# A change to a kernel

A Trainium2 kernel in raw Bass. Each change is traced through the code before it is run; then its result is given, and at the end why.

## The inputs

The reference program's inputs, by name, type and shape:

~~~text
x: float32 [1250, 512]
src: int32 [20000]
dst: int32 [20000]
L0_gnn_W_self: float32 [512, 512]
L0_gnn_W_neigh: float32 [512, 512]
L0_gnn_b: float32 [512]
L0_mix_w_qkv: float32 [512, 1536]
L0_mix_w_proj: float32 [512, 512]
L0_mix_b_proj: float32 [512]
L0_ffn_w_gate: float32 [1408, 512]
L0_ffn_w_up: float32 [1408, 512]
L0_ffn_w_down: float32 [512, 1408]
~~~

## The kernel

This version passes the check below. Parts that the changes do not touch are left out, as marked.

~~~python
from contextlib import ExitStack
import concourse.bass as bass
from concourse import mybir
F32 = mybir.dt.float32
F32R = mybir.dt.float32r
F16 = mybir.dt.float16
I32 = mybir.dt.int32
ALU = mybir.AluOpType
ACT = mybir.ActivationFunctionType
AX_X = mybir.AxisListType.X
P = 128
N = 1250
D = 512
KC = D // P
NT = (N + P - 1) // P
ROWS = [min(P, N - i * P) for i in range(NT)]
CHUNKS = [(0, 512), (512, 1024), (1024, N)]
CH = len(CHUNKS)
TILES_PER_CHUNK = 512 // P
HEAD = 64
EDGES = 20000
COLS = 2
UK = 125
UNIT = COLS * UK
STEP = 2
ROUND = 2
RING = ROUND * STEP
UNITS = EDGES // UNIT
SRC_W = NT * P
FFN = 1408
FT = FFN // P
UNITS_W = 3 * FT
HIGH_BITS = 12
LN_EPS = 1e-5
Q_EPS = 1e-5
Z_EPS = 1e-6
NORM_EPS = 1e-12
SLOPE = 0.01
BIG = 999.0
PASSES = [(0, 0), (0, 1), (1, 0)]
def gnn_mix_ffn_kernel(nc, x, src, dst, W_self, W_neigh, b, w_qkv, w_proj, b_proj, w_gate, w_up, w_down, out):
    ctx = ExitStack()
    with ctx:
        arena = 16512
        def at(name, shape, dt, offset):
            return nc.alloc_sbuf_tensor_at(name, shape, dt, offset=arena + offset)
        def sem(name):
            return ctx.enter_context(nc.semaphore(name))
        x_sb = at("x_sb", [P, NT, D], F32, 0)
        XT = 20480
        xnT = [at("xnT_h", [P, KC, N], F32R, XT), at("xnT_l", [P, KC, N], F32R, XT + 20000)]
        wdT = [[None] * FT, [None] * FT]
        WB = 60544
        raw_w = at("raw_w", [P, 2, KC, D], F32, WB)
        WS = WB + 16384
# ... lines 56 to 70 left out
        WT = WB + 2 * 55008
# ... lines 72 to 115 left out
        ps = ctx.enter_context(nc.psum_tensor("ps", [P, 8, 512], F32))
# ... lines 117 to 142 left out
        att_done, y_ready = sem("att_done"), sem("y_ready")
        yt_done, yh_ready, yl_ready = sem("yt_done"), sem("yh_ready"), sem("yl_ready")
        mix_done, mix_added = sem("mix_done"), sem("mix_added")
        p_done, ph_ready, p_ready = sem("p_done"), sem("ph_ready"), sem("p_ready")
        s_done, s_ready = sem("s_done"), sem("s_ready")
        gnn_const = sem("gnn_const")
        hot_free = sem("hot_free")
        hot_ready = sem("hot_ready")
        a_done = sem("a_done")
        a_copied, deg_ready = sem("a_copied"), sem("deg_ready")
        at_done, ah_ready, a_ready = sem("at_done"), sem("ah_ready"), sem("a_ready")
        msg_done, g_read, h_ready, ss_ready, nrm_ready = (sem("msg_done"), sem("g_read"), sem("h_ready"),
                                                         sem("ss_ready"), sem("nrm_ready"))
        st2_ready, sd2_ready, rs2_ready, xn2_ready = (sem("st2_ready"), sem("sd2_ready"), sem("rs2_ready"),
                                                     sem("xn2_ready"))
        t2_done, t2h_ready, xn2T_ready = sem("t2_done"), sem("t2h_ready"), sem("xn2T_ready")
        f_in = [sem(f"f_in{s}") for s in range(3)]
        qa_ready, q_ready = sem("qa_ready"), sem("q_ready")
        ft_done, fh_ready, fw_ready = sem("ft_done"), sem("fh_ready"), sem("fw_ready")
        gu_done, silu_ready, hid_ready, hh_ready, hl_ready = (sem("gu_done"), sem("silu_ready"), sem("hid_ready"),
                                                             sem("hh_ready"), sem("hl_ready"))
        ffn1_done = sem("ffn1_done")
        down_done, y_final = sem("down_done"), sem("y_final")
        out_done = sem("out_done")
        dve_step, act_step, pool_step = sem("dve_step"), sem("act_step"), sem("pool_step")
        LEAD = 2
        X_LOADS = [(0, 2), (2, 6), (6, NT - 1), (NT - 1, NT)]
        STAT_GROUPS = [(0, 2), (2, 6), (6, NT)]
        K_, V_, Q_, PROJ_, NEIGH_, SELF_ = range(6)
        W_BLOCKS = [w_qkv[:, D:2 * D], w_qkv[:, 2 * D:3 * D], w_qkv[:, 0:D], w_proj, W_neigh, W_self]
        def w_of(block, q):
            return w_hl[block % 3][q]
        T_BANK, K_BANK, V_BANK, ACC_BANK = 0, 2, 4, 6
        ATT_BANK = 4
        A_BANK, AT_BANK = 5, 3
        PE_GU = 2
        def cols(i):
            return slice(i * P, i * P + ROWS[i])
        def counts_ps(width):
            return ps[:, A_BANK:A_BANK + 3, :].rearrange("p b n -> p (b n)")[:, 0:width]
        def msg_bank(d):
            return 2 - d % 2
        def next_weight(j, c):
            if j == 0:
                return LEAD if c == 1 else None
            return 2 * j + c + LEAD if c < 2 else None
        def mid_weight(j, c):
            return LEAD + 1 if (j, c) == (1, 0) else None
        def weight_bank(u):
            return AT_BANK + u if u < LEAD else T_BANK + u % 2
        POOL_NORMS = NT - 2
        SPLIT_EARLY = 2 * FT + 1
        EARLY_QUANT = (6, 7)
        DEG = N
        AT_GROUPS = [(0, 4), (4, 8), (8, NT)]
        def head_rows(i, width):
            bank = ATT_BANK + 2 * (i % 2)
            return ps[0:ROWS[i], bank:bank + 2, :].rearrange("p b (h n) -> p (b h) n", h=2)[:, :, 0:width]
        def normed_rows(eng, d):
            r = ROWS[d]
            s = d % 2
            eng.wait_ge(rs2_ready, d + 1)
            if d >= 2:
                eng.wait_ge(t2_done, d - 1)
            eng.tensor_scalar(xn[0:r, s], x_sb[0:r, d, :], mv2[0:r, s, 0:1], col[0:r, 10 + s:11 + s],
                              ALU.subtract, ALU.mult).then_inc(xn2_ready, 1)
        def ffn_weight(u):
            if u < 2 * FT:
                w = (w_gate, w_up)[u % 2]
                return w[(u // 2) * P:(u // 2 + 1) * P, :].rearrange("p (k n) -> p k n", k=KC)
            j = u - 2 * FT
            return w_down.rearrange("(c p) f -> p c f", p=P)[:, :, j * P:(j + 1) * P]
        def gu_T(u, q):
            return guT0[u][q] if u < 2 else guT[u % 4][q]
        def ffn_weight_T(u, q):
            if u < 2 * FT:
                return gu_T(u, q)[:, :, :]
            return wdT[q][u - 2 * FT][:, :].rearrange("p (c n) -> p c n", c=KC)
        ATT_LAG, YT_LAG = 5, 7
        MIX_LAG = CH * KC
        def unit_of(i, offset, u):
            return nc.s_assert_within(i * RING + offset + u, 0, UNITS - 1, skip_runtime_bounds_check_because=
                                      "a window's first unit is at least 0 and its last at most the last unit")
        def load_start(eng, d):
            return eng.value_load(wreg[0:1, 0, d:d + 1], min_val=0, max_val=UNITS // STEP * NT)
        def load_end(eng, d):
            return eng.value_load(wreg[0:1, 2, d:d + 1], min_val=0, max_val=2 * UNITS // STEP * NT)
        def counts_have_low(starts, d):
            return starts[d + 1] - starts[d] > (2 ** HIGH_BITS - 1) // (RING * UNIT)
        DOWN_A = 6
        block = ctx.enter_context(nc.Block())
        @block.sync
        def _(sp):
            def load_x(g):
                i0, i1 = X_LOADS[g]
                if i1 < NT:
                    sp.dma_start(x_sb[:, i0:i1, :], x[i0 * P:i1 * P, :].rearrange("(i p) n -> p i n", p=P)
                                 ).then_inc(x_in[g], 16)
                else:
                    sp.dma_start(x_sb[0:ROWS[-1], i0, :], x[i0 * P:N, :]).then_inc(x_in[g], 16)
            def load_w(blk):
                sp.dma_start(raw_w[:, blk % 2], W_BLOCKS[blk].rearrange("(k p) n -> p k n", p=P)
                             ).then_inc(raw_in[blk % 2], 16)
# ... lines 246 to 270 left out
        def _(pool):
            steps = [0]
            def step(ins):
                steps[0] += 1
                ins.then_inc(pool_step, 1)
                pool.wait_ge(pool_step, steps[0])
            step(pool.iota(ident[:, :], pattern=[[1, P]], base=0, channel_multiplier=-1,
                           allow_small_or_imprecise_dtypes=True))
            pool.tensor_scalar(ident[:, :], ident[:, :], 0.0, None, ALU.is_equal).then_inc(consts, 1)
            pool.memset(vx[:, :, :, P:P + 2], 1.0).then_inc(consts, 1)
            step(pool.iota(prefix[:, :], pattern=[[1, NT + 1]], base=0, channel_multiplier=-1,
                           allow_small_or_imprecise_dtypes=True))
            pool.tensor_scalar(prefix[:, :], prefix[:, :], 0.0, None, ALU.is_gt).then_inc(consts, 1)
            pool.iota(thr[:, :], pattern=[[0, 1]], base=0, channel_multiplier=P,
                      allow_small_or_imprecise_dtypes=True).then_inc(consts, 1)
# ... lines 286 to 289 left out
            def w_low(blk):
                pool.wait_ge(wh_ready, blk + 1)
                pool.tensor_tensor(w_of(blk, 1)[:, :, :], raw_w[:, blk % 2], w_of(blk, 0)[:, :, :].bitcast(F32),
                                   ALU.subtract).then_inc(w_ready, 1)
            w_low(Q_)
            pool.wait_ge(bias_in, 32)
# ... lines 296 to 309 left out
            pool.memset(src_hot[:, :, N:SRC_W], 1.0).then_inc(gnn_const, 1)
            def quant_diff(u):
                pool.wait_ge(qa_ready, u + 1)
                if u >= 2:
                    pool.wait_ge(ft_done, u - 1)
                pool.tensor_tensor(q_f[:, u % 2], q_f[:, u % 2], raw_f[:, u % 3], ALU.subtract).then_inc(q_ready, 1)
            for s in range(3, NT + 1):
                if s - 3 < POOL_NORMS:
                    normed_rows(pool, s - 3)
                if s in EARLY_QUANT:
                    quant_diff(EARLY_QUANT.index(s))
            for u in range(LEAD, 2 * LEAD):
                quant_diff(u)
            for j in range(FT):
                for c, (c0, c1) in enumerate(CHUNKS):
                    g = j * CH + c
                    pool.wait_ge(hh_ready, g + 1)
                    pool.tensor_tensor(hT[1][:, j, c0:c1], act_f[g % 3][:, 0:c1 - c0],
                                       hT[0][:, j, c0:c1].bitcast(F32), ALU.subtract).then_inc(hl_ready, 1)
                    for u in (mid_weight(j, c), next_weight(j, c)):
                        if u is not None and u < SPLIT_EARLY:
                            quant_diff(u + LEAD)
            for u in range(SPLIT_EARLY + LEAD, UNITS_W):
                quant_diff(u)
        @block.scalar
        def _(act):
            def w_high(blk):
                act.wait_ge(raw_in[blk % 2], 16 * (blk // 2 + 1))
                if blk >= 3:
                    act.wait_ge(w_used, blk - 2)
                act.activation(w_of(blk, 0)[:, :, :], raw_w[:, blk % 2], ACT.Copy).then_inc(wh_ready, 1)
            def std(g):
                i0, i1 = STAT_GROUPS[g]
                act.wait_ge(stat_done, g + 1)
                act.activation(rstd[:, i0:i1], mv[:, i0:i1, 1], ACT.Sqrt, bias=eps_c[:, 0:1]).then_inc(std_done, 1)
            def high_T(i, done, dest, ready):
                act.wait_ge(done, i + 1)
                act.activation(dest[0][:, :, cols(i)], ps[:, T_BANK + i % 2, :].rearrange(
                    "p (k n) -> p k n", k=KC)[:, :, 0:ROWS[i]], ACT.Copy).then_inc(ready, 1)
            def k_exp(i):
                r = ROWS[i]
                act.wait_ge(k_done, i + 1)
                if i >= 2:
                    act.wait_ge(kf_ready, i - 1)
                act.activation(ex[0:r, i % 2], ps[0:r, K_BANK + i % 2, :], ACT.Exp).then_inc(ek_ready, 1)
            def v_copy(i):
                r = ROWS[i]
                act.wait_ge(v_done, i + 1)
                if i == 0:
                    act.wait_ge(consts, 2)
                if i >= 2:
                    act.wait_ge(acc_done, i - 1)
                act.activation(vx[0:r, i % 2, :, 0:P],
                               ps[0:r, V_BANK + i % 2, :].rearrange("p (h n) -> p h n", h=KC),
                               ACT.Copy).then_inc(v_ready, 1)
            act.wait_ge(eps_set, 1)
            act.activation(col[:, 12:13], eps_c[:, 0:1], ACT.Sqrt)
# ... lines 367 to 382 left out
            for s in range(NT + YT_LAG):
                if s < CH * KC:
# ... lines 385 to 388 left out
                    act.activation(ex[:, s % 2, 0:c1 - c0], ps[:, K_BANK + s % 2, 0:c1 - c0],
                                   ACT.Exp).then_inc(ek_ready, 1)
                if s == CH * KC:
                    w_high(SELF_)
                if s >= YT_LAG:
                    high_T(s - YT_LAG, yt_done, yT, yh_ready)
            for i in range(NT):
                r = ROWS[i]
                act.wait_ge(p_done, i + 1)
                act.activation(pn[0][0:r, i, :], ps[0:r, V_BANK + i % 2, :], ACT.Copy).then_inc(ph_ready, 1)
            def counts_copy(d):
                act.wait_ge(a_done, d + 1)
                if d >= 1:
                    act.wait_ge(at_done, 3 * d)
                    act.wait_ge(deg_ready, d)
                act.activation(cnt_sb[:, 0:DEG + 1], counts_ps(DEG + 1), ACT.Copy).then_inc(a_copied, 1)
            def counts_high(d, n):
                b0, b1 = AT_GROUPS[n]
                act.wait_ge(at_done, 3 * d + n + 1)
                act.activation(cnt[0][:, b0:b1, :], ps[:, AT_BANK + (3 * d + n) % 2, 0:(b1 - b0) * P].rearrange(
                    "p (k n) -> p k n", k=b1 - b0), ACT.Copy).then_inc(ah_ready, 1)
            def normed_high_T(d):
                act.wait_ge(t2_done, d + 1)
                act.activation(xnT[0][:, :, cols(d)], ps[:, T_BANK, :].rearrange(
                    "p (k n) -> p k n", k=KC)[:, :, 0:ROWS[d]], ACT.Copy).then_inc(t2h_ready, 1)
            def norm_of(d):
                r = ROWS[d]
                act.wait_ge(h_ready, d + 1)
                act.activation(junk[0:r, :], kf[0:r, d % 2], ACT.Square, accum_out=col[0:r, d % 2:d % 2 + 1]
                               ).then_inc(act_step, 1)
                act.wait_ge(act_step, d + 1)
                act.activation(col[0:r, 2 + d % 2:3 + d % 2], col[0:r, d % 2:d % 2 + 1], ACT.Sqrt).then_inc(ss_ready, 1)
            def std2(d):
                r = ROWS[d]
                act.wait_ge(st2_ready, d + 1)
                act.activation(col[0:r, 4 + d % 2:5 + d % 2], mv2[0:r, d % 2, 1:2], ACT.Sqrt, bias=eps_c[0:r, 0:1]
                               ).then_inc(sd2_ready, 1)
            for s in range(NT + 1):
                if s >= 2:
                    norm_of(s - 2)
                if s >= 1:
                    counts_high(s - 1, 2)
                if s < NT:
                    counts_copy(s)
                    counts_high(s, 0)
                    counts_high(s, 1)
                if s >= 2:
                    std2(s - 2)
                if s >= 3:
                    normed_high_T(s - 3)
            def weight_high(u):
                act.wait_ge(ft_done, u + 1)
                if u < 2 * FT and u >= 6:
                    act.wait_ge(gu_done, 2 * CH * ((u - 4) // 2) + 2 * CH)
                if u == 2 * FT + 1:
                    act.wait_ge(ffn1_done, 1)
                act.activation(ffn_weight_T(u, 0), ps[:, weight_bank(u), :].rearrange("p (k n) -> p k n", k=KC),
                               ACT.Copy).then_inc(fh_ready, 1)
            for u in range(LEAD):
                weight_high(u)
            norm_of(NT - 1)
            std2(NT - 1)
            normed_high_T(NT - 2)
            for j in range(FT):
                for c, (c0, c1) in enumerate(CHUNKS):
                    g = j * CH + c
                    w = c1 - c0
                    act.wait_ge(gu_done, 2 * g + 1)
                    if g >= 3:
                        act.wait_ge(hl_ready, g - 2)
                    act.activation(act_f[g % 3][:, 0:w], ps[:, PE_GU + c, 0:w], ACT.Silu).then_inc(silu_ready, 1)
                    if g == 0:
                        normed_high_T(NT - 1)
                    if mid_weight(j, c) is not None:
                        weight_high(mid_weight(j, c))
                    act.wait_ge(hid_ready, g + 1)
                    act.activation(hT[0][:, j, c0:c1], act_f[g % 3][:, 0:w], ACT.Copy).then_inc(hh_ready, 1)
                    u = next_weight(j, c)
                    if u is not None and u < SPLIT_EARLY:
                        weight_high(u)
            for u in range(SPLIT_EARLY, UNITS_W):
                weight_high(u)
        @block.vector
        def _(dve):
            steps = [0]
            def step(ins):
                steps[0] += 1
                ins.then_inc(dve_step, 1)
                dve.wait_ge(dve_step, steps[0])
            step(dve.memset(mv[:, :, :], 1.0))
            dve.memset(eps_c[:, :], LN_EPS).then_inc(eps_set, 1)
            def stats_of(g):
                for i in range(*STAT_GROUPS[g]):
                    r = ROWS[i]
                    for n, (i0, i1) in enumerate(X_LOADS):
                        if i == i0:
                            dve.wait_ge(x_in[n], 16)
                    step(dve.bn_stats(stats[0:r, i % 2, :], x_sb[0:r, i, :]))
                    last = dve.bn_aggr(mv[0:r, i, :], stats[0:r, i % 2, :])
                last.then_inc(stat_done, 1)
            def one_over_std(g):
                i0, i1 = STAT_GROUPS[g]
                dve.wait_ge(std_done, g + 1)
                step(dve.reciprocal(rstd[:, i0:i1], rstd[:, i0:i1]))
            def layer_norm(i):
                r = ROWS[i]
                if i >= 2:
                    dve.wait_ge(t_done, i - 1)
                dve.tensor_scalar(xn[0:r, i % 2], x_sb[0:r, i, :], mv[0:r, i, 0:1], rstd[0:r, i:i + 1],
                                  ALU.subtract, ALU.mult).then_inc(xn_ready, 1)
            def k_feature(i):
                r = ROWS[i]
                dve.wait_ge(ek_ready, i + 1)
                step(dve.tensor_scalar(ex[0:r, i % 2], ex[0:r, i % 2], 1.0, None, ALU.min))
                if i >= 2:
                    dve.wait_ge(acc_done, i - 1)
                dve.scalar_tensor_tensor(out=kf[0:r, i % 2], in0=ps[0:r, K_BANK + i % 2, :], scalar=0.0,
                                         in1=ex[0:r, i % 2], op0=ALU.max, op1=ALU.add).then_inc(kf_ready, 1)
            def low_T(i, high_done, dest, ready):
                dve.wait_ge(high_done, i + 1)
                dve.tensor_tensor(dest[1][:, :, cols(i)], ps[:, T_BANK + i % 2, :].rearrange(
                    "p (k n) -> p k n", k=KC)[:, :, 0:ROWS[i]], dest[0][:, :, cols(i)].bitcast(F32),
                    ALU.subtract).then_inc(ready, 1)
            stats_of(0)
            one_over_std(0)
# ... lines 514 to 517 left out
            for blk in (K_, V_):
                dve.wait_ge(wh_ready, blk + 1)
                dve.tensor_tensor(w_of(blk, 1)[:, :, :], raw_w[:, blk], w_of(blk, 0)[:, :, :].bitcast(F32),
                                  ALU.subtract).then_inc(wkv_ready, 1)
            stats_of(1)
            one_over_std(1)
# ... lines 524 to 540 left out
            for h in range(2):
                part = slice(HEAD * h, HEAD * h + HEAD)
                dve.tensor_copy(kvb[part, :, part], acc[part, :, part])
                dve.tensor_copy(kvb[part, :, P + h:P + h + 1], acc[part, :, P:P + 1]).then_inc(kvb_ready, 1)
            dve.wait_ge(e_t, 1)
            dve.tensor_copy(edge[0:UK, :, :, :].rearrange("p a k m -> p (a k m)"),
# ... lines 547 to 568 left out
            def windows_out():
                dve.wait_ge(e_row, 1)
                step(dve.tensor_copy(wrow[0:1, :, :], ps[0:1, V_BANK, 0:48].rearrange("p (a n) -> p a n", a=3)))
                dve.tensor_copy(wreg[0:1, 0, 0:NT + 1], wrow[0:1, 0, 0:NT + 1])
                dve.scalar_tensor_tensor(out=wreg[0:1, 1, 0:NT], in0=wrow[0:1, 0, 0:NT], scalar=-float(RING),
                                         in1=wrow[0:1, 1, 0:NT], op0=ALU.mult, op1=ALU.add)
                dve.scalar_tensor_tensor(out=wreg[0:1, 2, 0:NT], in0=wrow[0:1, 0, 0:NT], scalar=float(ROUND),
                                         in1=wrow[0:1, 2, 0:NT], op0=ALU.mult, op1=ALU.add).then_inc(e_reg, 1)
            windows_out()
            def q_feature(g):
                c0, c1 = CHUNKS[g // KC]
                w = c1 - c0
                dve.wait_ge(ek_ready, NT + g + 1)
                step(dve.tensor_scalar(ex[:, g % 2, 0:w], ex[:, g % 2, 0:w], 1.0, None, ALU.min))
                dve.scalar_tensor_tensor(out=qfT[:, g % KC, c0:c1], in0=ps[:, K_BANK + g % 2, 0:w], scalar=0.0,
                                         in1=ex[:, g % 2, 0:w], op0=ALU.max, op1=ALU.add).then_inc(qf_ready, 1)
            def divide(i):
                r = ROWS[i]
                dve.wait_ge(att_done, i + 1)
                step(dve.tensor_scalar(rz[0:r, i % 2], head_rows(i, P + 2)[:, :, P:P + 2], Z_EPS, None, ALU.add))
                step(dve.reciprocal(rz[0:r, i % 2], rz[0:r, i % 2]))
                if i >= 2:
                    dve.wait_ge(yt_done, i - 1)
                dve.tensor_tensor(xn[0:r, i % 2].rearrange("p (c h n) -> p c h n", c=KC, h=2),
                                  head_rows(i, P).rearrange("p c (h n) -> p c h n", h=2),
                                  rz[0:r, i % 2].unsqueeze(3).to_broadcast([r, KC, 2, HEAD]),
                                  ALU.mult).then_inc(y_ready, 1)
            def add_mix(i):
                r = ROWS[i]
                if i == 0:
                    dve.wait_ge(xb_ready, NT)
                dve.wait_ge(mix_done, i + 1)
                dve.tensor_tensor(x_sb[0:r, i, :], ps[0:r, K_BANK + i % 2, :], x_sb[0:r, i, :],
                                  ALU.add).then_inc(mix_added, 1)
# ... lines 603 to 617 left out
            for i in range(NT):
                r = ROWS[i]
                dve.wait_ge(ph_ready, i + 1)
                dve.tensor_tensor(pn[1][0:r, i, :], ps[0:r, V_BANK + i % 2, :], pn[0][0:r, i, :].bitcast(F32),
                                  ALU.subtract).then_inc(p_ready, 1)
                dve.wait_ge(s_done, i + 1)
                dve.tensor_tensor(self_sb[0:r, i, :], ps[0:r, T_BANK + i % 2, :], b_bc[0:r, :],
# ... lines 625 to 627 left out
            def unit_rows(d, i, u):
                m = unit_of(i, offsets[d], u)
                slots = slice(u * COLS, (u + 1) * COLS)
                dve.wait_ge(hot_free, i * RING + (u + 1))
                dve.tensor_tensor(dst_hot[0:UK, slots, :],
                                  iota[0:UK, d * P:(d + 1) * P].unsqueeze(1).to_broadcast([UK, COLS, P]),
                                  edge[0:UK, 1, :, bass.ds(m, 1)].to_broadcast([UK, COLS, P]), ALU.is_equal)
                for k in range(COLS):
                    last = dve.tensor_scalar(src_hot[0:UK, u * COLS + k, 0:N], iota[0:UK, 0:N],
                                             edge[0:UK, 0, k, bass.ds(m, 1)], None, ALU.is_equal)
                last.then_inc(hot_ready, 1)
            def hot_rows(d):
                with dve.Fori(starts[d], starts[d + 1]) as i:
                    for u in range(STEP):
                        unit_rows(d, i, u)
                    with dve.If(i * ROUND + 1 < ends[d]):
                        for u in range(STEP, RING):
                            unit_rows(d, i, u)
                    with dve.Else():
                        dve.wait_ge(hot_free, i * RING + RING)
                        dve.memset(pad[:, 0:1], 0.0).then_inc(hot_ready, STEP)
            def degree(d):
                dve.wait_ge(a_copied, d + 1)
                step(dve.tensor_scalar(col[:, 6:7], cnt_sb[:, DEG:DEG + 1], 1.0, None, ALU.max))
                dve.reciprocal(rdeg[:, d:d + 1], col[:, 6:7]).then_inc(deg_ready, 1)
            def counts_low(d, groups):
                with dve.If(counts_have_low(starts, d)):
                    for n in groups:
                        b0, b1 = AT_GROUPS[n]
                        dve.wait_ge(ah_ready, 3 * d + n + 1)
                        dve.tensor_tensor(cnt[1][:, b0:b1, :],
                                          ps[:, AT_BANK + (3 * d + n) % 2, 0:(b1 - b0) * P].rearrange(
                                              "p (k n) -> p k n", k=b1 - b0),
                                          cnt[0][:, b0:b1, :].bitcast(F32), ALU.subtract).then_inc(a_ready, 1)
                with dve.Else():
                    dve.wait_ge(ah_ready, 3 * d + groups[-1] + 1)
                    dve.sem_inc(a_ready, len(groups))
            def normed_low_T(d):
                dve.wait_ge(t2h_ready, d + 1)
                dve.tensor_tensor(xnT[1][:, :, cols(d)], ps[:, T_BANK, :].rearrange(
                    "p (k n) -> p k n", k=KC)[:, :, 0:ROWS[d]], xnT[0][:, :, cols(d)].bitcast(F32),
                    ALU.subtract).then_inc(xn2T_ready, 1)
            def hidden_node(d):
                r = ROWS[d]
                s = d % 2
                dve.wait_ge(msg_done, d + 1)
                dve.wait_ge(deg_ready, d + 1)
                dve.scalar_tensor_tensor(out=kf[0:r, s], in0=ps[0:r, msg_bank(d), :], scalar=rdeg[0:r, d:d + 1],
                                         in1=self_sb[0:r, d, :], op0=ALU.mult, op1=ALU.add).then_inc(g_read, 1)
                dve.wait_ge(g_read, d + 1)
                dve.scalar_tensor_tensor(out=kf[0:r, s], in0=kf[0:r, s], scalar=SLOPE, in1=kf[0:r, s],
                                         op0=ALU.mult, op1=ALU.max).then_inc(h_ready, 1)
            def add_normed(d):
                r = ROWS[d]
                s = d % 2
                dve.wait_ge(h_ready, d + 1)
                dve.wait_ge(ss_ready, d + 1)
                step(dve.tensor_scalar(col[0:r, 8:9], col[0:r, 2 + s:3 + s], NORM_EPS, None, ALU.max))
                step(dve.reciprocal(col[0:r, 9:10], col[0:r, 8:9]))
                step(dve.scalar_tensor_tensor(out=x_sb[0:r, d, :], in0=kf[0:r, s], scalar=col[0:r, 9:10],
                                              in1=x_sb[0:r, d, :], op0=ALU.mult, op1=ALU.add))
                step(dve.bn_stats(stats[0:r, s, :], x_sb[0:r, d, :]))
                dve.bn_aggr(mv2[0:r, s, :], stats[0:r, s, :]).then_inc(st2_ready, 1)
            def layer_norm2(d):
                r = ROWS[d]
                s = d % 2
                dve.wait_ge(st2_ready, d + 1)
                dve.wait_ge(sd2_ready, d + 1)
                dve.reciprocal(col[0:r, 10 + s:11 + s], col[0:r, 4 + s:5 + s]).then_inc(rs2_ready, 1)
                if d >= POOL_NORMS:
                    normed_rows(dve, d)
            def quantize(u):
                s = u % 3
                m = u % 2
                dve.wait_ge(f_in[s], 16 * (u // 3 + 1))
                step(dve.tensor_reduce(scal[:, m, 0, :], raw_f[:, s], AX_X, ALU.add, apply_absolute_value=True))
                step(dve.tensor_scalar(scal[:, m, 0, :], scal[:, m, 0, :], 1.0 / P, Q_EPS, ALU.mult, ALU.add))
                dve.tensor_scalar(scal[:, m, 1, :], scal[:, m, 0, :], 0.5, None, ALU.mult)
                step(dve.tensor_scalar(scal[:, m, 2, :], scal[:, m, 0, :], -0.5, None, ALU.mult))
                if u >= 2:
                    dve.wait_ge(ft_done, u - 1)
                for c in range(KC):
                    dve.tensor_scalar(q_f[:, m, c, :], raw_f[:, s, c, :], scal[:, m, 1, c:c + 1],
                                      scal[:, m, 0, c:c + 1], ALU.is_gt, ALU.mult)
                for c in range(KC):
                    last = dve.tensor_scalar(raw_f[:, s, c, :], raw_f[:, s, c, :], scal[:, m, 2, c:c + 1],
                                             scal[:, m, 0, c:c + 1], ALU.is_lt, ALU.mult)
                last.then_inc(qa_ready, 1)
            def weight_low(u):
                dve.wait_ge(fh_ready, u + 1)
                dve.tensor_tensor(ffn_weight_T(u, 1), ps[:, weight_bank(u), :].rearrange("p (k n) -> p k n", k=KC),
                                  ffn_weight_T(u, 0).bitcast(F32), ALU.subtract).then_inc(fw_ready, 1)
            for s in range(NT + 1):
                if s < NT:
                    hot_rows(s)
                if s >= 1:
                    counts_low(s - 1, (0, 1))
                    degree(s - 1)
                if s >= 2:
                    hidden_node(s - 2)
                if s >= 4:
                    normed_low_T(s - 4)
                if s >= 3:
                    layer_norm2(s - 3)
                if s >= 1:
                    counts_low(s - 1, (2,))
                if s >= 2:
                    add_normed(s - 2)
                if s in EARLY_QUANT:
                    quantize(EARLY_QUANT.index(s))
            for u in range(LEAD):
                weight_low(u)
            normed_low_T(NT - 3)
            hidden_node(NT - 1)
            layer_norm2(NT - 2)
            add_normed(NT - 1)
            layer_norm2(NT - 1)
            normed_low_T(NT - 2)
            quantize(LEAD)
            for j in range(FT):
                for c, (c0, c1) in enumerate(CHUNKS):
                    g = j * CH + c
                    w = c1 - c0
                    u = mid_weight(j, c)
                    if u is not None:
                        weight_low(u)
                        quantize(u + LEAD)
                    dve.wait_ge(gu_done, 2 * g + 2)
                    dve.wait_ge(silu_ready, g + 1)
                    dve.tensor_tensor(act_f[g % 3][:, 0:w], ps[:, PE_GU + CH + c, 0:w], act_f[g % 3][:, 0:w],
                                      ALU.mult).then_inc(hid_ready, 1)
                    if g == 0:
                        normed_low_T(NT - 1)
                        quantize(LEAD + 1)
                    u = next_weight(j, c)
                    if u is not None and u < SPLIT_EARLY:
                        weight_low(u)
                        quantize(u + LEAD)
            for u in range(SPLIT_EARLY, UNITS_W):
                weight_low(u)
                if u + LEAD < UNITS_W:
                    quantize(u + LEAD)
            for i in range(NT):
                r = ROWS[i]
                bank = PE_GU + i % DOWN_A
                dve.wait_ge(down_done, i + 1)
                dve.tensor_tensor(x_sb[0:r, i, :], ps[0:r, bank, :], x_sb[0:r, i, :], ALU.add).then_inc(y_final, 1)
        @block.tensor
        def _(pe):
            def transposes(i, source, bank):
                r = ROWS[i]
                for k in range(KC):
                    last = pe.transpose(ps[:, bank, k * P:k * P + r], source[0:r, k * P:(k + 1) * P], ident[0:r, 0:r])
                return last
            def product(out_, pairs):
                n = 0
                for lhs, rhs in pairs:
                    for ql, qr in PASSES:
                        last = pe.matmul(out_, lhs(ql), rhs(qr), start=(n == 0), stop=(n == 3 * len(pairs) - 1))
                        n += 1
                return last
            def node_rows(i, blk, bank, left=xnT):
                return product(ps[0:ROWS[i], bank, :],
                               [(lambda q, k=k: left[q][:, k, cols(i)], lambda q, k=k: w_of(blk, q)[:, k, :])
                                for k in range(KC)])
            def kv_accumulate(i):
                r = ROWS[i]
                pe.wait_ge(kf_ready, i + 1)
                pe.wait_ge(v_ready, i + 1)
                for pr in range(KC):
                    last = pe.matmul(ps[:, ACC_BANK + pr // 2, 256 * (pr % 2):256 * (pr % 2) + P + 2],
                                     kf[0:r, i % 2, pr * P:(pr + 1) * P], vx[0:r, i % 2, pr, :],
                                     start=(i == 0 and pr % 2 == 0), stop=(i == NT - 1 and pr % 2 == 1), skip_group_check=True)
                last.then_inc(acc_done, 1)
            pe.wait_ge(consts, 1)
            for s in range(NT + 3):
# ... lines 804 to 817 left out
                if s < NT:
                    pe.wait_ge(xn_ready, s + 1)
                    if s >= 2:
                        pe.wait_ge(xnT_ready, s - 1)
                    transposes(s, xn[:, s % 2, :], T_BANK + s % 2).then_inc(t_done, 1)
                if s >= 3:
                    kv_accumulate(s - 3)
# ... lines 825 to 839 left out
            def window_rows():
                pe.wait_ge(e_win, 1)
                pe.wait_ge(e_copied, 1)
                pe.matmul(ps[0:1, V_BANK, 0:NT + 1], wcol[:, 7:8], prefix[:, :], start=True, stop=False,
                          skip_group_check=True)
                pe.matmul(ps[0:1, V_BANK, 32:32 + NT], wcol[:, 5:6], ident[0:NT, 0:NT], start=False, stop=False,
                          skip_group_check=True)
                pe.matmul(ps[0:1, V_BANK, 16:16 + NT], wcol[:, 3:4], ident[0:NT, 0:NT], start=False, stop=True,
                          skip_group_check=True).then_inc(e_row, 1)
            def q_rows(g):
                c0, c1 = CHUNKS[g // KC]
                c = g % KC
                if g >= 2:
                    pe.wait_ge(qf_ready, g - 1)
                product(ps[:, K_BANK + g % 2, 0:c1 - c0],
                        [(lambda q, k=k: w_of(Q_, q)[:, k, c * P:(c + 1) * P], lambda q, k=k: xnT[q][:, k, c0:c1])
                         for k in range(KC)]).then_inc(q_done, 1)
            def attend(i):
                pe.wait_ge(qf_ready, KC * (i // TILES_PER_CHUNK + 1))
                if i == 0:
                    pe.wait_ge(kvb_ready, 2)
                    pe.wait_ge(e_reg, 1)
                if i >= 2:
                    pe.wait_ge(y_ready, i - 1)
                for c in range(KC):
                    last = pe.matmul(head_rows(i, P + 2)[:, c, :], qfT[:, c, cols(i)], kvb[:, c, :],
                                     start=(c % 2 == 0), stop=(c % 2 == 1), skip_group_check=True)
                last.then_inc(att_done, 1)
            pe.wait_ge(w_ready, Q_ - 1)
            for s in range(NT + MIX_LAG):
# ... lines 870 to 875 left out
                if YT_LAG <= s < NT + YT_LAG:
                    i = s - YT_LAG
                    pe.wait_ge(y_ready, i + 1)
                    if i >= 2:
                        pe.wait_ge(yl_ready, i - 1)
                    transposes(i, xn[:, i % 2, :], T_BANK + i % 2).then_inc(yt_done, 1)
                if s == CH * KC:
                    pe.wait_ge(q_done, CH * KC)
                    pe.sem_inc(w_used, 1)
                    pe.wait_ge(w_ready, PROJ_ - 1)
                    pe.wait_ge(qf_ready, CH * KC)
                if s >= MIX_LAG:
                    i = s - MIX_LAG
# ... lines 889 to 897 left out
            for i in range(NT):
# ... lines 899 to 903 left out
                ends.append(load_end(pe, i))
                node_rows(i, SELF_, T_BANK + i % 2).then_inc(s_done, 1)
            pe.wait_ge(s_done, NT)
            pe.sem_inc(w_used, 2)
            starts.append(load_start(pe, NT))
            def count_unit(i, u):
                pe.wait_ge(hot_ready, i * RING + (u + 1))
                for k in range(u * COLS, (u + 1) * COLS):
                    for n0 in (0, 512, 1024):
                        n1 = min(n0 + 512, N + 2)
                        hot = pe.matmul(ps[:, A_BANK + n0 // 512, 0:n1 - n0], dst_hot[0:UK, k, :],
                                        src_hot[0:UK, k, n0:n1], start=False, stop=False, skip_group_check=True)
                hot.then_inc(hot_free, 1)
            def count_edges(d):
                if d == 0:
                    pe.wait_ge(gnn_const, 3)
                    pe.wait_ge(p_ready, NT)
                    pe.sem_inc(hot_free, RING)
                else:
                    pe.wait_ge(a_copied, d)
                for bank in range(3):
                    pe.matmul(ps[:, A_BANK + bank, :], zero16[:, 0:P], zero16[:, :], start=True, stop=False,
                              skip_group_check=True)
                with pe.Fori(starts[d], starts[d + 1]) as i:
                    for u in range(STEP):
                        count_unit(i, u)
                    with pe.If(i * ROUND + 1 < ends[d]):
                        for u in range(STEP, RING):
                            count_unit(i, u)
                    with pe.Else():
                        pe.wait_ge(hot_ready, i * RING + RING)
                        pe.matmul(ps[:, A_BANK, 0:2], zero16[:, 0:P], zero16[:, 0:2], start=False, stop=False,
                                  skip_group_check=True).then_inc(hot_free, STEP)
                for bank in range(3):
                    last = pe.matmul(ps[:, A_BANK + bank, 0:2], zero16[:, 0:P], zero16[:, 0:2], start=False, stop=True,
                                     skip_group_check=True)
                last.then_inc(a_done, 1)
            def counts_T(d, n):
                b0, b1 = AT_GROUPS[n]
                pe.wait_ge(a_copied, d + 1)
                if 3 * d + n == 0:
                    pe.wait_ge(mix_added, NT)
                elif 3 * d + n >= 2:
                    pe.wait_ge(a_ready, 3 * d + n - 1)
                for s in range(b0, b1):
                    last = pe.transpose(ps[0:ROWS[s], AT_BANK + (3 * d + n) % 2, (s - b0) * P:(s - b0 + 1) * P],
                                        cnt_sb[:, s * P:s * P + ROWS[s]], ident[:, :])
                last.then_inc(at_done, 1)
            def messages(d):
                def add(s, ql, qr, start=False):
                    pe.matmul(ps[0:ROWS[d], msg_bank(d), :], cnt[ql][0:ROWS[s], s, 0:ROWS[d]],
                              pn[qr][0:ROWS[s], s, :], start=start, stop=False, skip_group_check=True)
                if d == 0:
                    pe.wait_ge(mix_added, NT)
                elif d == 1:
                    pe.wait_ge(s_ready, NT)
                else:
                    pe.wait_ge(g_read, d - 1)
                for s in range(NT):
                    for n in range(len(AT_GROUPS)):
                        if s == AT_GROUPS[n][0]:
                            pe.wait_ge(a_ready, 3 * d + n + 1)
                    for qr in (0, 1):
                        add(s, 0, qr, start=(s == 0 and qr == 0))
                with pe.If(counts_have_low(starts, d)):
                    for s in range(NT):
                        add(s, 1, 0)
                pe.matmul(ps[:, msg_bank(d), 0:2], zero16[:, 0:P], zero16[:, 0:2], start=False, stop=True,
                          skip_group_check=True).then_inc(msg_done, 1)
            def normed_T(d):
                pe.wait_ge(xn2_ready, d + 1)
                if d == 0:
                    pe.wait_ge(s_ready, NT)
                else:
                    pe.wait_ge(xn2T_ready, d)
                transposes(d, xn[:, d % 2, :], T_BANK).then_inc(t2_done, 1)
            for s in range(NT + 1):
                if s < NT:
                    count_edges(s)
                if s >= 1:
                    counts_T(s - 1, 2)
                    messages(s - 1)
                if s < NT:
                    counts_T(s, 0)
                    counts_T(s, 1)
                if s >= 3:
                    normed_T(s - 3)
            def weight_T(u):
                pe.wait_ge(q_ready, u + 1)
                if u == LEAD:
                    pe.wait_ge(xn2T_ready, NT)
                elif u == LEAD + 1:
                    pe.wait_ge(g_read, NT)
                elif u > LEAD + 1:
                    pe.wait_ge(fw_ready, u - 1)
                for k in range(KC):
                    last = pe.transpose(ps[:, weight_bank(u), k * P:(k + 1) * P], q_f[:, u % 2, k, :], ident[:, :])
                last.then_inc(ft_done, 1)
            def gate_up(j, c):
                c0, c1 = CHUNKS[c]
                g = j * CH + c
                for part in range(2):
                    pe.wait_ge(fw_ready, 2 * j + part + 1)
                    if part == 0 and j > 0:
                        pe.wait_ge(hid_ready, g - CH + 1)
                    elif part == 0:
                        pe.wait_ge(xn2T_ready, min(NT, TILES_PER_CHUNK * (c + 1)))
                        if c == 0:
                            pe.wait_ge(g_read, NT - 1)
                        else:
                            pe.wait_ge(fw_ready, c)
                    last = product(ps[:, PE_GU + part * CH + c, 0:c1 - c0],
                                   [(lambda q, k=k: gu_T(2 * j + part, q)[:, k, :],
                                     lambda q, k=k: xnT[q][:, k, c0:c1]) for k in range(KC)])
                    last.then_inc(gu_done, 1)
                    if part == 0 and mid_weight(j, c) is not None:
                        weight_T(mid_weight(j, c))
            for u in range(LEAD):
                weight_T(u)
            for j in range(FT):
                for c in range(CH):
                    gate_up(j, c)
                    if j == 0 and c < 2:
                        normed_T(NT - 2 + c)
                    u = next_weight(j, c)
                    if u is not None:
                        weight_T(u)
            pe.wait_ge(gu_done, 2 * CH * FT)
            pe.sem_inc(ffn1_done, 1)
            def down(i, j):
                for n, (ql, qr) in enumerate(PASSES):
                    last = pe.matmul(ps[0:ROWS[i], PE_GU + i % DOWN_A, :], hT[ql][:, j, cols(i)], wdT[qr][j][:, :],
                                     start=(j == 0 and n == 0), stop=(j == FT - 1 and n == 2))
                if j == FT - 1:
                    last.then_inc(down_done, 1)
            for j in range(FT):
                pe.wait_ge(fw_ready, 2 * FT + j + 1)
                pe.wait_ge(hl_ready, CH * (j + 1))
                for i in range(DOWN_A):
                    if j == 0:
                        pe.wait_ge(hid_ready, CH * (FT - 1) + i % CH + 1)
                    down(i, j)
                if 2 * FT + j + LEAD < UNITS_W:
                    weight_T(2 * FT + j + LEAD)
            for i in range(DOWN_A, NT):
                pe.wait_ge(y_final, i - DOWN_A + 1)
                for j in range(FT):
                    down(i, j)
_INS = ['x', 'src', 'dst', 'L0_gnn_W_self', 'L0_gnn_W_neigh', 'L0_gnn_b', 'L0_mix_w_qkv', 'L0_mix_w_proj',
        'L0_mix_b_proj', 'L0_ffn_w_gate', 'L0_ffn_w_up', 'L0_ffn_w_down']
def kernel(**inputs):
# ... lines 1055 to 1060 left out
    for name in _INS:
        a = _np.ascontiguousarray(inputs[name])
        arrays[f"in_{name}"] = a
        args.append(nc.dram_tensor(f"in_{name}", a.shape, _mybir.dt.from_np(a.dtype), kind="ExternalInput").ap())
    args.append(nc.dram_tensor("out_0", (N, D), _mybir.dt.float32, kind="ExternalOutput").ap())
# ... lines 1066 to 1069 left out
~~~

## The check

Each version is built for the chip and then run in the instruction-level simulator with its race detector on. The run must end, and the outputs must be finite and agree with the reference within bounds. A version can fail by a data race, a semaphore race, a deadlock, NaN or inf, wrong values, a read of memory that it has not written, or a refusal by the build. The simulator fills memory that was never written with NaN and refuses most reads of bytes that still belong to an earlier tile.

## Change 1, to the kernel above

~~~diff
--- before.py
+++ after.py
@@ -184,12 +184,13 @@
             return 2 - d % 2
         def next_weight(j, c):
             if j == 0:
-                return LEAD if c == 1 else None
+                return LEAD + c - 1 if c >= 1 else None
             return 2 * j + c + LEAD if c < 2 else None
-        def mid_weight(j, c):
-            return LEAD + 1 if (j, c) == (1, 0) else None
+        def split_beside(j, c):
+            u = next_weight(j, c)
+            return u if u is not None and u < SPLIT_EARLY else None
         def weight_bank(u):
-            return AT_BANK + u if u < LEAD else T_BANK + u % 2
+            return A_BANK + 1 + u if u < LEAD else T_BANK + u % 2
         POOL_NORMS = NT - 2
         SPLIT_EARLY = 2 * FT + 1
         EARLY_QUANT = (6, 7)
@@ -326,9 +327,8 @@
                     pool.wait_ge(hh_ready, g + 1)
                     pool.tensor_tensor(hT[1][:, j, c0:c1], act_f[g % 3][:, 0:c1 - c0],
                                        hT[0][:, j, c0:c1].bitcast(F32), ALU.subtract).then_inc(hl_ready, 1)
-                    for u in (mid_weight(j, c), next_weight(j, c)):
-                        if u is not None and u < SPLIT_EARLY:
-                            quant_diff(u + LEAD)
+                    if split_beside(j, c) is not None:
+                        quant_diff(split_beside(j, c) + LEAD)
             for u in range(SPLIT_EARLY + LEAD, UNITS_W):
                 quant_diff(u)
         @block.scalar
@@ -423,6 +423,14 @@
                 act.wait_ge(st2_ready, d + 1)
                 act.activation(col[0:r, 4 + d % 2:5 + d % 2], mv2[0:r, d % 2, 1:2], ACT.Sqrt, bias=eps_c[0:r, 0:1]
                                ).then_inc(sd2_ready, 1)
+            def weight_high(u):
+                act.wait_ge(ft_done, u + 1)
+                if u < 2 * FT and u >= 6:
+                    act.wait_ge(gu_done, 2 * CH * ((u - 4) // 2) + 2 * CH)
+                if u == 2 * FT + 1:
+                    act.wait_ge(ffn1_done, 1)
+                act.activation(ffn_weight_T(u, 0), ps[:, weight_bank(u), :].rearrange("p (k n) -> p k n", k=KC),
+                               ACT.Copy).then_inc(fh_ready, 1)
             for s in range(NT + 1):
                 if s >= 2:
                     norm_of(s - 2)
@@ -436,16 +444,9 @@
                     std2(s - 2)
                 if s >= 3:
                     normed_high_T(s - 3)
-            def weight_high(u):
-                act.wait_ge(ft_done, u + 1)
-                if u < 2 * FT and u >= 6:
-                    act.wait_ge(gu_done, 2 * CH * ((u - 4) // 2) + 2 * CH)
-                if u == 2 * FT + 1:
-                    act.wait_ge(ffn1_done, 1)
-                act.activation(ffn_weight_T(u, 0), ps[:, weight_bank(u), :].rearrange("p (k n) -> p k n", k=KC),
-                               ACT.Copy).then_inc(fh_ready, 1)
-            for u in range(LEAD):
-                weight_high(u)
+                if s == NT - 1:
+                    for u in range(LEAD):
+                        weight_high(u)
             norm_of(NT - 1)
             std2(NT - 1)
             normed_high_T(NT - 2)
@@ -459,13 +460,10 @@
                     act.activation(act_f[g % 3][:, 0:w], ps[:, PE_GU + c, 0:w], ACT.Silu).then_inc(silu_ready, 1)
                     if g == 0:
                         normed_high_T(NT - 1)
-                    if mid_weight(j, c) is not None:
-                        weight_high(mid_weight(j, c))
                     act.wait_ge(hid_ready, g + 1)
                     act.activation(hT[0][:, j, c0:c1], act_f[g % 3][:, 0:w], ACT.Copy).then_inc(hh_ready, 1)
-                    u = next_weight(j, c)
-                    if u is not None and u < SPLIT_EARLY:
-                        weight_high(u)
+                    if split_beside(j, c) is not None:
+                        weight_high(split_beside(j, c))
             for u in range(SPLIT_EARLY, UNITS_W):
                 weight_high(u)
         @block.vector
@@ -725,6 +723,9 @@
                     degree(s - 1)
                 if s >= 2:
                     hidden_node(s - 2)
+                if s == NT:
+                    for u in range(LEAD):
+                        weight_low(u)
                 if s >= 4:
                     normed_low_T(s - 4)
                 if s >= 3:
@@ -735,32 +736,26 @@
                     add_normed(s - 2)
                 if s in EARLY_QUANT:
                     quantize(EARLY_QUANT.index(s))
-            for u in range(LEAD):
-                weight_low(u)
-            normed_low_T(NT - 3)
+            quantize(LEAD)
             hidden_node(NT - 1)
             layer_norm2(NT - 2)
+            normed_low_T(NT - 3)
             add_normed(NT - 1)
             layer_norm2(NT - 1)
             normed_low_T(NT - 2)
-            quantize(LEAD)
+            quantize(LEAD + 1)
             for j in range(FT):
                 for c, (c0, c1) in enumerate(CHUNKS):
                     g = j * CH + c
                     w = c1 - c0
-                    u = mid_weight(j, c)
-                    if u is not None:
-                        weight_low(u)
-                        quantize(u + LEAD)
                     dve.wait_ge(gu_done, 2 * g + 2)
                     dve.wait_ge(silu_ready, g + 1)
                     dve.tensor_tensor(act_f[g % 3][:, 0:w], ps[:, PE_GU + CH + c, 0:w], act_f[g % 3][:, 0:w],
                                       ALU.mult).then_inc(hid_ready, 1)
                     if g == 0:
                         normed_low_T(NT - 1)
-                        quantize(LEAD + 1)
-                    u = next_weight(j, c)
-                    if u is not None and u < SPLIT_EARLY:
+                    u = split_beside(j, c)
+                    if u is not None:
                         weight_low(u)
                         quantize(u + LEAD)
             for u in range(SPLIT_EARLY, UNITS_W):
@@ -977,17 +972,6 @@
                 else:
                     pe.wait_ge(xn2T_ready, d)
                 transposes(d, xn[:, d % 2, :], T_BANK).then_inc(t2_done, 1)
-            for s in range(NT + 1):
-                if s < NT:
-                    count_edges(s)
-                if s >= 1:
-                    counts_T(s - 1, 2)
-                    messages(s - 1)
-                if s < NT:
-                    counts_T(s, 0)
-                    counts_T(s, 1)
-                if s >= 3:
-                    normed_T(s - 3)
             def weight_T(u):
                 pe.wait_ge(q_ready, u + 1)
                 if u == LEAD:
@@ -999,6 +983,21 @@
                 for k in range(KC):
                     last = pe.transpose(ps[:, weight_bank(u), k * P:(k + 1) * P], q_f[:, u % 2, k, :], ident[:, :])
                 last.then_inc(ft_done, 1)
+            for s in range(NT + 1):
+                if s < NT:
+                    count_edges(s)
+                if s >= 1:
+                    counts_T(s - 1, 2)
+                    messages(s - 1)
+                if s < NT:
+                    counts_T(s, 0)
+                    counts_T(s, 1)
+                if 3 <= s < NT:
+                    normed_T(s - 3)
+                if s == NT - 1:
+                    pe.wait_ge(a_copied, NT)
+                    for u in range(LEAD):
+                        weight_T(u)
             def gate_up(j, c):
                 c0, c1 = CHUNKS[c]
                 g = j * CH + c
@@ -1016,10 +1015,8 @@
                                    [(lambda q, k=k: gu_T(2 * j + part, q)[:, k, :],
                                      lambda q, k=k: xnT[q][:, k, c0:c1]) for k in range(KC)])
                     last.then_inc(gu_done, 1)
-                    if part == 0 and mid_weight(j, c) is not None:
-                        weight_T(mid_weight(j, c))
-            for u in range(LEAD):
-                weight_T(u)
+                    if part == 0 and g == 0:
+                        normed_T(NT - 3)
             for j in range(FT):
                 for c in range(CH):
                     gate_up(j, c)
~~~

### Trace

1. The hunks, in order.
 - Helpers: `next_weight(0, c)` gives 2 at c=1 and 3 at c=2. `mid_weight` goes and `split_beside` comes. `weight_bank(0..1)` moves from banks 3, 4 to 6, 7.
 - Pool: `quant_diff(split_beside + LEAD)` follows the low split wherever `split_beside` is not None (`q_f`, `q_ready`).
 - ACT: `weight_high` is defined earlier, and units 0, 1 run at the end of s=9 (`ft_done`, `fh_ready`). In the FFN loop the mid call goes.
 - DVE: `weight_low(0..1)` moves into s=10 after `hidden_node(8)`. The tail order becomes `quantize(2)`, `hidden_node(9)`, `layer_norm2(8)`, `normed_low_T(7)`, `add_normed(9)`, `layer_norm2(9)`, `normed_low_T(8)`, `quantize(3)`.
 - PE: `normed_T(s-3)` stops at d=6. `weight_T(0..1)` follows it at s=9 behind `a_copied >= NT`. `normed_T(7)` runs after part 0 of `gate_up(0,0)`.

2. Banks 6 and 7 for units 0, 1. Here NT=10, `A_BANK` = 5, and counting uses 5 to 7. Does `weight_T(0)` overwrite counts still being read? `pe.wait_ge(a_copied, NT)` means ACT has completed `counts_copy(9)`, the last reader. The next PE writes there are gate_up part 1, c=1 and c=2. Part 1 of the first gate_up waits `fw_ready, 2`, so both low splits have finished with banks 6 and 7. Closed by that line.

3. Banks 3 and 4. The old `fw_ready, c` waits in `gate_up` guarded unit 0, 1 weights there. Now the last readers are the splits of counts groups 28 and 29 (d=9). `messages(9)` waits `a_ready` up to 30. Each `a_ready` increment follows either the low split or, in the Else, `dve.wait_ge(ah_ready, ...)`, hence the ACT copy. PE passes these before gate_up. Bank 2 was last used by `messages(8)`, and `g_read, NT - 1` = 9 covers its reader. Bank 5 is covered by `a_copied`.

4. Does moving the weights to s=9 deadlock? ACT at s=9 runs `normed_high_T(6)`, then waits `ft_done` 1, 2. PE at s=9 reaches `weight_T(0)` after `counts_T(9,1)` (`a_ready` 27, from DVE s=9) and `normed_T(6)`. The latter needs `xn2_ready` 7 and `xn2T_ready` 6, both traceable to DVE s=9. `q_ready` 1 and 2 come from Pool at s=6 and 7. No step needs DVE s=10, so ACT is released and DVE s=10 gets `fh_ready` 1, 2.

5. Next at s=10, DVE needs `msg_done` 9 for `hidden_node(8)`, from PE s=9. ACT `norm_of(8)` needs `h_ready` 9, given there. `counts_T(9,2)` needs `a_ready` 28, given at the start of DVE s=10. `messages(9)` needs 30, given after `counts_high(9,2)`. ACT `std2(8)` follows DVE `add_normed(8)`. ACT `normed_high_T(7)` then waits `t2_done` 8 for PE `normed_T(7)`, reached after gate_up part 0, which needs `fw_ready` 1, `xn2T_ready` 4 and `g_read` 9. All are already given; there is no cycle.

6. Later trips. `normed_T(8)` follows gate_up(0,0), and `normed_T(9)` follows gate_up(0,1), which needs `xn2T_ready` 8, given by DVE `normed_low_T(7)`. At g=0 DVE runs `normed_low_T(9)`, so `weight_T(2)` passes `xn2T_ready` 10. `quantize(2)` waits `ft_done` 1 and `quantize(3)` waits 2, so both `q_f` slots are free. In a middle trip, j=5, `next_weight` and `split_beside` give 12 and 13 on all engines. At j=10, c=0 gives 22, below `SPLIT_EARLY` 23, and c=1 gives 23, which is deferred by ACT and DVE. The counts agree.

7. `guT0` addresses are left out, so an overlap with buffers read by `messages(9)` cannot be judged.

8. The reordered DVE tail and `xn2_ready`. `normed_rows` increments it from two engines: `normed_rows(pool, s - 3)` for d=0..7 (`POOL_NORMS` = 8) and `normed_rows(dve, d)` for d=8, 9. PE waits by count: `pe.wait_ge(xn2_ready, d + 1)`. Is Pool's eighth increment still ahead of DVE's first?
 - Before, `normed_low_T(7)` stood ahead of `layer_norm2(8)`. It waits `t2h_ready, 8`, after `t2_done` 8, after PE had seen `xn2_ready` 8. That chain ordered Pool's d=7 first.
 - After, `layer_norm2(8)` precedes it. Its waits are `st2_ready` 9, `sd2_ready` 9, `rs2_ready` 9 and, in `normed_rows`, `t2_done, 7`. `t2_done` 7 proves only that d=6 was transposed.

9. Could another wait carry Pool d=7? `quantize(2)` waits `f_in[2]` for its first load and `ft_done` 1. `hidden_node(9)` waits `msg_done` 10 and `deg_ready` 10; `messages(9)` waits `g_read` 8 and `a_ready` 30. `sd2_ready` 9 comes from ACT `std2(8)`, ahead of `normed_high_T(7)`. None involves Pool's d=7. Pool itself waits only `rs2_ready` 8 and `t2_done` 6, and nothing makes DVE await its completion. The Trainium skill's overview says the engines run independent instruction streams synchronised only by semaphores.

10. Numbers: with Pool through d=6, `xn2_ready` is 7. DVE's `normed_rows(8)` can make it 8. PE's `normed_T(7)` wait for 8 is then met while Pool may still be writing `xn[:, 1]`. The count no longer identifies its producer, which is a semaphore race; the possible stale read of `xn[:, 1]` follows from it.

11. Remaining shared state: is `xn[:, 0]` safe for d=8? `t2_done` 7 covers its reader. `col` 10 and `mv2[:, 0]` were read by Pool d=6, and `normed_low_T(6)` at DVE s=10 already implies that finished. `add_normed(9)` rewrites `mv2[:, 1]`, read by Pool d=7, but it comes after `normed_low_T(7)`, so it is ordered.

12. Forecast: the PSUM moves and the new waits hold and no deadlock appears. The moved `layer_norm2(8)` leaves two unordered increments able to meet `xn2_ready >= 8`, and a detector working on ordering should report it whatever the timing. The data race on `xn[:, 1]` is its consequence and ranks second; hidden aliasing of `guT0` stays open.

Verdict before the run: it fails with a semaphore race (chance of passing: 8 in 100).

### Result

The version failed with a semaphore race.

~~~text
SemaphoreRace: DVE (I-3403) increments semaphore 167:xn2_ready from 8 to 9 and is not ordered after PE (I-6668)'s wait for it >= 8, which can be met by Pool (I-322) (incremented it to 8) and also by this update: on hardware the wait may pass after either.
~~~

## Trying a fix

Steps 8 to 10 found it: PE's wait for `xn2_ready` >= 8 means Pool's eighth increment, but DVE's, shown as 8 to 9, can arrive first. `layer_norm2(8)` must await Pool's eighth; a DVE wait supplies that and keeps the new tail order.

~~~diff
--- before.py
+++ after.py
@@ -693,4 +693,6 @@
                 dve.wait_ge(sd2_ready, d + 1)
                 dve.reciprocal(col[0:r, 10 + s:11 + s], col[0:r, 4 + s:5 + s]).then_inc(rs2_ready, 1)
+                if d == POOL_NORMS:
+                    dve.wait_ge(xn2_ready, POOL_NORMS)
                 if d >= POOL_NORMS:
                     normed_rows(dve, d)
~~~

DVE's first increment now follows all eight that PE's wait counts, so it cannot stand in for Pool's. Pool's d=7 needs only `rs2_ready` 8 and `t2_done` 6, both supplied without DVE's d=8, so the new wait closes no cycle. No count or buffer changes. The main risk is a second fault behind this one, such as `guT0` sharing bytes with data that `messages(9)` still reads; its address is left out. Passing is likelier than not. Chance of passing: 80 in 100.

The patched version passed the check.

The pass confirms in the simulator that the wait ends the reported race and closes no cycle; the patched version was not run on a chip. It cures the fault. It gives up any overlap of DVE's `normed_rows(dve, 8)` with Pool's d=7. Putting `normed_low_T(NT - 3)` back ahead of `layer_norm2(NT - 2)` is another place to mend, untried, and would undo part of the change.

## Why change 1 failed

A counted wait tolerates an increment it did not count if that is ordered after the wait or after the counted increments. The old place of `normed_low_T(NT - 3)` ensured this through PE's wait; the patch ensures it through Pool's increments. On a chip an unlucky schedule could let PE transpose `xn[:, 1]` too early; the overview skill page says engines synchronise only through semaphores. Wrong data was not shown.

The trace in hindsight. The forecast was right, by the right cause; steps 8 to 10 decided it and hold. Step 11 is false in one point: it calls the rewrite of `mv2[:, 1]` by `add_normed(9)` ordered because `normed_low_T(7)` comes first. That chain runs through PE's wait for `xn2_ready` 8, which by step 10 DVE's own increment can meet, so in the failing version it does not prove that Pool's d=7 had finished reading. The patched version restores that order too, since DVE itself waits for Pool's eighth increment before `add_normed(9)`. Step 7 rested on left-out addresses; the patch leaves placement alone and passes in the simulator, which shows no clash there. The same pass supports steps 2 to 6 on banks and deadlock, in the simulator only.

To carry over. When a change reorders waits on an engine that shares a counting semaphore with another producer, check whether a moved wait was what ordered this engine's first increment after the increments that the consumer's wait counts, or after that wait itself; either order is enough.
